# Criss-cross attention, then a Fourier-domain channel mixer and depthwise MLP

A Trainium2 kernel in Tile, and a series of changes to it. Each change is traced through the code, then its result is given.

`attention` walks a list of tasks, four H blocks and four W blocks of 32 lines per image, in a software pipeline: in iteration n block n + 1 is projected, block n is scored, and blocks n - 1 to n - 5 are finished. TensorE writes scores and products into four PSUM slots of tag `ps`, VectorE takes the maxima, ScalarE does the exponentials and most copies out of PSUM, and GpSimd, or VectorE for the last three blocks, merges the H and W results into `s.xb`. Merged blocks go to `x2`; `norm_step` then forms row sums and sums of squares in `s.t`, `inverse_root` turns them into a scale, and the scaled rows are written over the `yw` tile and stored to `xn`. `mixer` reads `x2` and `xn` back and runs the Fourier transforms and the depthwise MLP by a plan of its own. The framework orders conflicting tile accesses by semaphores, except that two TensorE instructions get queue order only, and `tc.manual_schedule` covers TensorE, ScalarE, VectorE and GpSimd in the attention loop.

## The inputs

The reference program's inputs, by name, type and shape:

~~~text
x: float32 [8, 128, 128, 64]
L0_conv_w_q: float32 [64, 8]
L0_conv_b_q: float32 [8]
L0_conv_w_k: float32 [64, 8]
L0_conv_b_k: float32 [8]
L0_conv_w_v: float32 [64, 64]
L0_conv_b_v: float32 [64]
L0_conv_gamma: float32 [1]
L1_conv_g1: float32 [64]
L1_conv_b1: float32 [64]
L1_conv_g2: float32 [64]
L1_conv_b2: float32 [64]
L1_conv_w_te: float32 [64, 128]
L1_conv_b_te: float32 [128]
L1_conv_w_fc: float32 [256, 256]
L1_conv_b_fc: float32 [256]
L1_conv_w_tp: float32 [128, 64]
L1_conv_b_tp: float32 [64]
L1_conv_w_fe: float32 [64, 128]
L1_conv_b_fe: float32 [128]
L1_conv_w_dw: float32 [3, 3, 1, 128]
L1_conv_b_dw: float32 [128]
L1_conv_w_fp: float32 [128, 64]
L1_conv_b_fp: float32 [64]
~~~

## The kernel

This version passes the check below. Parts that the changes do not touch are left out, as marked.

~~~python
from contextlib import ExitStack
import numpy as np
import concourse.bass as bass
import concourse.tile as tile
from concourse import mybir
from concourse._compat import with_exitstack
from concourse.masks import make_identity
F32 = mybir.dt.float32
BF16 = mybir.dt.bfloat16
I32 = mybir.dt.int32
AF = mybir.ActivationFunctionType
ALU = mybir.AluOpType
AX = mybir.AxisListType
PSUM = bass.MemoryType.PSUM
DRAM = bass.MemoryType.DRAM
P = 128
C = 64
D8 = 8
HID = 128
R = 32
NBLK = P // R
NEG = -1.0e30
EPS = 1e-3
GROUPS = [[0, 64]] + [list(range(k, min(k + 4, 64))) for k in range(1, 64, 4)]
PRODS = 3
BY_DMA, BY_DMA_LAST = (1, 2), 1
PERIOD, GROUP0, GROUP, BACK0, BACK, CHUNK0, CHUNK, STAY, LOADX = 262.0, 0.5, 10.2, 174.8, 4.7, 22.4, 13.9, 0.0, -10.2
CH = 8
LN = 16
def dft_tables():
    n = np.arange(P)
    kw = np.arange(64)
    ang = 2.0 * np.pi * (np.outer(n, kw) % P) / P
    rw = np.stack([np.cos(ang), -np.sin(ang)], axis=2)
    rw[:, 0, 1] = np.where(n % 2 == 0, 1.0, -1.0)
    rw = rw.reshape(P, P)
    full = 2.0 * np.pi * (np.outer(n, n) % P) / P
    cos, sin = np.cos(full), np.sin(full)
    k = np.arange(64)
    back = 2.0 * np.pi * (np.outer(k, n) % P) / P
    re = 2.0 * np.cos(back) / P
    re[0] = 1.0 / P
    im = -2.0 * np.sin(back) / P
    im[0] = np.where(n % 2 == 0, 1.0, -1.0) / P
    idw = np.concatenate([re, im], axis=0)
    out = np.concatenate([rw, cos, sin, -sin, cos / P, sin / P, -sin / P, idw], axis=1)
    return np.ascontiguousarray(out.astype(np.float32))
TBL_W = 8 * P
def border_marks():
    out = np.zeros((3, 8 + P), np.float32)
    out[0, 0:8:2] = out[1, 1:8:2] = 1.0
    out[0, 8:] = 1.0
    out[1, 8] = out[2, 7 + P] = 1.0
    return out
def inverse_root(engine, fused, s, q, t):
    e = engine
    e.tensor_tensor(t, s, s, ALU.mult)
    e.tensor_scalar(q, q, 1.0 / C, EPS, ALU.mult, ALU.add)
    if fused:
        e.scalar_tensor_tensor(out=q, in0=t, scalar=-1.0 / (C * C), in1=q, op0=ALU.mult, op1=ALU.add)
    else:
        e.tensor_scalar(t, t, -1.0 / (C * C), None, ALU.mult)
        e.tensor_tensor(q, q, t, ALU.add)
    e.tensor_scalar(s.bitcast(I32), q.bitcast(I32), -0.5, float(0x5F3759DF), ALU.mult, ALU.add)
    e.tensor_scalar(q, q, -0.5, None, ALU.mult)
    for _ in range(3):
        e.tensor_tensor(t, s, s, ALU.mult)
        e.tensor_tensor(t, t, q, ALU.mult)
        if fused:
            e.scalar_tensor_tensor(out=s, in0=t, scalar=1.5, in1=s, op0=ALU.add, op1=ALU.mult)
        else:
            e.tensor_scalar(t, t, 1.5, None, ALU.add)
            e.tensor_tensor(s, s, t, ALU.mult)
PARTS = (
    ("ident", P, P), ("wplus", P, 2 * HID), ("wminus", P, 2 * HID), ("wtp", P, C), ("wtpn", P, C), ("wfe", P, HID),
# ... lines 76 to 78 left out
MORE = (
# ... lines 80 to 82 left out
PACKED = sum(p[2] for p in PARTS)
ADDED = sum(p[2] for p in MORE)
def fields(t, parts):
    out, at = {}, 0
    for name, rows, cols in parts:
        out[name] = t[0:rows, at : at + cols]
        at += cols
    return out
def preparation(nc, pool, ps, ident, prm, marks, packed, thirds):
    (g1, b1, g2, b2, w_te, b_te, w_fc, b_fc, w_tp, b_tp, w_fe, b_fe, w_dw, b_dw, w_fp, b_fp) = prm
    HW = float(P * P)
    v, dma = nc.vector, nc.sync.dma_start
    flat = lambda: pool.tile([P, 2 * R, C + 1], F32, tag="yw", name="pk").rearrange("p r c -> p (r c)")
    tmp, pk = flat(), flat()[:, 0 : PACKED + ADDED]
    f = fields(pk, PARTS + MORE)
    at = [0]
    def cut(rows, cols):
        at[0] += cols
        return tmp[0:rows, at[0] - cols : at[0]]
    wte, wfr, wtt, cen = cut(C, HID), cut(C, HID), cut(P, C), cut(C, C)
    wfc = cut(P, 4 * HID).rearrange("p (s d) -> p s d", s=2)
    wrow = cut(P, 9 * HID).rearrange("p (t d) -> p t d", t=9)
    col, bte, bfe0, u = cut(C, 4), cut(P, 1), cut(P, 1), cut(P, 1)
    bt, rows3, cols3, fix = cut(P, 9).rearrange("p (a b) -> p a b", a=3), cut(P, 3), cut(P, 3), cut(P, 8)
    nc.gpsimd.memset(pk, 0.0)
    nc.gpsimd.memset(f["e0"][:, 0:1], HW)
    dma(out=wte, in_=w_te)
    dma(out=wfc, in_=w_fc.rearrange("(s p) d -> p s d", p=P))
    for n, w in enumerate((g1, b1, g2, b2)):
        dma(out=col[:, n : n + 1], in_=w.unsqueeze(1))
    dma(out=bte, in_=b_te.unsqueeze(1))
    dma(out=bfe0, in_=b_fe.unsqueeze(1))
    dma(out=wfr, in_=w_fe)
    dma(out=f["bfc"], in_=b_fc.rearrange("(s p) -> p s", p=P))
    dma(out=f["wtp"], in_=w_tp)
    dma(out=f["btp"], in_=b_tp.unsqueeze(0))
    dma(out=f["wdw"], in_=w_dw.rearrange("a b o d -> d (a b o)"))
    dma(out=f["bdw"], in_=b_dw.unsqueeze(1))
    dma(out=f["wfp"], in_=w_fp)
    bfp = cut(3, C)
    dma(out=bfp, in_=b_fp.unsqueeze(0).to_broadcast([3, C]))
    split = pool.tile([3, CH * C + P + 3 * C], BF16, tag="split", name="split", bufs=1)
    dma(out=wrow, in_=w_dw.rearrange("a b o d -> (o a b) d").unsqueeze(0).to_broadcast([P, 9, HID]))
    dma(out=f["mark"], in_=marks[0:2, 0:8])
    dma(out=f["line"], in_=marks[:, 8 : 8 + P])
    hold = {}
    def first():
# ... lines 130 to 136 left out
        for n in range(1, 3):
            v.scalar_tensor_tensor(
                out=row, in0=parts[:, n, :], scalar=ident[0:3, n : n + 1], in1=row, op0=ALU.mult, op1=ALU.add
            )
        v.tensor_copy(
            split[:, 0 : CH * C].rearrange("p (n c) -> p n c", n=CH), row.unsqueeze(1).to_broadcast([3, CH, C])
        )
        nc.gpsimd.memset(split[:, CH * C : CH * C + P], 1.0)
        nc.gpsimd.dma_start(out=thirds, in_=split[:, 0 : CH * C + P])
        v.tensor_copy(f["ident"], ident)
        v.tensor_scalar(cen, ident[0:C, 0:C], -1.0 / C, None, ALU.add)
        v.tensor_scalar_mul(f["wtpn"], f["wtp"], -0.5)
        v.tensor_scalar_mul(f["wtp"], f["wtp"], 0.5)
        p = hold["a"] = ps.tile([P, 8, P], F32, tag="ps", name="pa")
# ... lines 151 to 156 left out
    def second():
        p = ps.tile([P, 8, P], F32, tag="ps", name="pb")
# ... lines 159 to 167 left out
    def third():
        lo, hi = slice(0, 64), slice(64, 128)
        for name, rows, dy in (
            ("wupp", lo, 0), ("wupp", hi, 1), ("wlow", lo, 1), ("wlow", hi, 2), ("wout", lo, 2), ("wout", hi, 0)
        ):
            w = f[name].rearrange("p (t d) -> p t d", t=3)
            v.tensor_tensor(
                w[rows, :, :], wrow[rows, 3 * dy : 3 * dy + 3, :],
                f["wfe"][rows, :].unsqueeze(1).to_broadcast([64, 3, HID]), ALU.mult,
            )
        v.tensor_scalar(bt.rearrange("p a b -> p (a b)"), f["wdw"], f["bfe"], None, ALU.mult)
        v.tensor_reduce(rows3, bt, AX.X, ALU.add)
        v.tensor_reduce(cols3, bt.rearrange("p a b -> p b a"), AX.X, ALU.add)
# ... lines 181 to 186 left out
    def fourth():
        p = ps.tile([P, 8, P], F32, tag="ps", name="pc")
# ... lines 189 to 191 left out
        ends = f["ends"].rearrange("p (n d) -> p n d", n=2)
        for n, (dst, cols) in enumerate(
            ((f["side"], slice(0, 2)), (ends[:, 0, :], slice(2, 5)), (ends[:, 1, :], slice(5, 8)))
        ):
            px = p[0 : cols.stop - cols.start, 4 + n, :]
            nc.tensor.matmul(px, lhsT=fix[:, cols], rhs=ident, start=True, stop=True)
            v.tensor_copy(dst, px)
        v.tensor_copy(f["wplus"], pw)
        v.tensor_copy(f["wminus"][0:64, :], pw[0:64, :])
        v.tensor_scalar_mul(f["wminus"][64:128, :], pw[64:128, :], -1.0)
        nc.gpsimd.dma_start(out=packed, in_=pk)
    return [first, second, third, fourth]
def attention(tc, nc, x, w_q, b_q, w_k, b_k, w_v, b_v, gamma, x2, xn, prm, marks, packed, thirds):
    NB = x.shape[0]
    with ExitStack() as ctx:
        const = ctx.enter_context(tc.tile_pool(name="a_const", bufs=1))
        p2 = ctx.enter_context(tc.tile_pool(name="a_p2", bufs=2))
        p4 = ctx.enter_context(tc.tile_pool(name="a_p4", bufs=4))
        xh = ctx.enter_context(tc.tile_pool(name="a_xh", bufs=2))
        late = ctx.enter_context(tc.tile_pool(name="a_late", bufs=2))
        xw = ctx.enter_context(tc.tile_pool(name="a_xw", bufs=6))
        ps = ctx.enter_context(tc.tile_pool(name="a_ps", bufs=4, space=PSUM))
        tasks = [(b, way, blk) for b in range(NB) for way in "HW" for blk in range(NBLK)]
        loaded = {}
        def fetch(n):
            if n >= len(tasks):
                return
            b, way, blk = tasks[n]
            lo = blk * R
            if way == "H":
                xb = xh.tile([P, R, C], F32, tag="xh", name="xb")
                nc.sync.dma_start(out=xb, in_=x[b, :, lo : lo + R, :])
            else:
                xb = xw.tile([P, R, C], F32, tag="xw", name="xb")
                nc.sync.dma_start(out=xb, in_=x[b, lo : lo + R, :, :].rearrange("h w c -> w h c"))
            loaded[n] = xb
        fetch(0)
        ident = const.tile([P, P], F32, tag="ident", name="ident")
        make_identity(nc, ident)
        negb = const.tile([P, P], BF16, tag="negb", name="negb")
        nc.vector.tensor_scalar_mul(negb, ident, NEG)
        identb = const.tile([P, P], BF16, tag="identb", name="identb")
        nc.vector.tensor_copy(identb, ident)
        mleft = const.tile([P, 4, P], BF16, tag="mleft", name="mleft")
        mright = const.tile([P, 32], BF16, tag="mright", name="mright")
        for q in range(4):
            rows = slice(32 * q, 32 * q + 32)
            nc.gpsimd.dma_start(out=mright[rows, :], in_=identb[0:32, 0:32])
            for t in range(4):
                nc.gpsimd.dma_start(out=mleft[rows, t, :], in_=negb[32 * t : 32 * t + 32, :])
        wq = const.tile([P, 32], F32, tag="wq", name="wq")
        wk = const.tile([P, 32], F32, tag="wk", name="wk")
        bq = const.tile([P, 1], F32, tag="bq", name="bq")
        bk = const.tile([P, 8], F32, tag="bk", name="bk")
        wv = const.tile([P, C], F32, tag="wv", name="wv")
        bv = const.tile([P, C], F32, tag="bv", name="bv")
        gam = const.tile([P, 1], F32, tag="gam", name="gam")
        nc.gpsimd.memset(wq, 0.0)
        nc.gpsimd.memset(wk, 0.0)
        nc.gpsimd.memset(bq, 0.0)
        bk1 = const.tile([P, 1], F32, tag="bk1", name="bk1")
        nc.gpsimd.memset(bk1, 0.0)
        nc.scalar.dma_start(out=gam, in_=gamma.unsqueeze(0).to_broadcast([P, 1]))
        for s in range(2):
            nc.scalar.dma_start(out=wq[64 * s : 64 * s + 64, 0:D8], in_=w_q)
            nc.scalar.dma_start(out=wk[64 * s : 64 * s + 64, 0:D8], in_=w_k)
            nc.scalar.dma_start(out=wv[64 * s : 64 * s + 64, :], in_=w_v)
        nc.scalar.dma_start(out=bv, in_=b_v.unsqueeze(0).to_broadcast([P, C]))
        for q in range(4):
            nc.sync.dma_start(out=bq[32 * q : 32 * q + D8, :], in_=b_q.unsqueeze(1))
            nc.sync.dma_start(out=bk1[32 * q : 32 * q + D8, :], in_=b_k.unsqueeze(1))
        nc.vector.tensor_copy(bk, bk1.to_broadcast([P, 8]))
        for q in range(4):
            nc.sync.dma_start(out=bk[32 * q + D8 : 32 * q + 2 * D8, :], in_=ident[0:D8, 0:D8])
        nc.vector.tensor_scalar_mul(wv, wv, gam)
        nc.vector.tensor_scalar_mul(bv, bv, gam)
        yh = late.tile([P, P, C + 1], F32, tag="yh", name="yh", bufs=1)
        vbuf = []
        for n in range(3):
            v = const.tile([P, R, C + 1], F32, tag="v%d" % n, name="v")
# ... lines 272 to 274 left out
        for n in range(3):
            m = const.tile([P, 4, 32], F32, tag="m%d" % n, name="m")
            nc.gpsimd.memset(m, 0.0)
            mbuf.append(m)
        class Block:
            def __init__(self, n, xb):
# ... lines 281 to 284 left out
                self.qt = p2.tile([P, 8, P], F32, tag="qt", name="qt")
                self.kt = p2.tile([P, 8, P], F32, tag="kt", name="kt")
                self.att = {}
            def turn(self):
                self.xts = []
                for t in range(2):
                    tp = ps.tile([P, 8, P], F32, tag="ps", name="tp")
# ... lines 292 to 296 left out
                    xt = p4.tile([P, 8, P], F32, tag="xt", name="xt", bufs=2)
                    nc.scalar.copy(xt, tp)
                    self.xts.append(xt)
            def queries(self):
                for w_, t_ in ((wq, self.qt), (wk, self.kt)):
                    pq = ps.tile([P, 2, 4, P], F32, tag="ps", name="pq")
                    for q in range(4):
                        for s in range(2):
                            rows = slice(64 * s, 64 * s + 64)
                            nc.tensor.matmul(
                                pq[32 * q : 32 * q + 32, s, :, :], lhsT=w_[rows, :],
                                rhs=self.xts[q // 2][rows, 4 * (q % 2) : 4 * (q % 2) + 4, :],
                                start=True, stop=True,
                            )
                    dst = t_.rearrange("p (j s) w -> p s j w", s=2)
                    if w_ is wq:
                        nc.scalar.activation(dst, pq, AF.Identity, bias=bq)
                    else:
                        b_ = bk.rearrange("p (j s) -> p s j", s=2).unsqueeze(3).to_broadcast([P, 2, 4, P])
                        nc.vector.tensor_tensor(dst, pq, b_, ALU.add)
            def values(self, t):
                vps = ps.tile([P, 2, 8, C], F32, tag="ps", name="vps")
                for j in range(8):
                    for z in (slice(0, 64), slice(64, 128)):
                        for s in range(2):
                            rows = slice(64 * s, 64 * s + 64)
                            nc.tensor.matmul(
                                vps[z, s, j, :], lhsT=self.xts[t][rows, j, z], rhs=wv[rows, :], start=True, stop=True
                            )
                nc.vector.tensor_tensor(
                    self.v[:, 16 * t : 16 * t + 16, 0:C].rearrange("p (j s) c -> p s j c", s=2), vps,
                    bv.unsqueeze(1).unsqueeze(1).to_broadcast([P, 2, 8, C]), ALU.add,
                )
            def shift(self, mt):
                nc.tensor.transpose(mt, self.pad.rearrange("p q i -> p (q i)"), ident)
                nc.vector.tensor_tensor(self.qt, self.qt, mt.unsqueeze(1).to_broadcast([P, 8, P]), ALU.add)
            def attend(self, a, k, y, extra=None):
                yp = ps.tile([P, 2, 512], F32, tag="ps", name="yp")
                yq = yp[:, :, 0 : 4 * (C + 1)].rearrange("p q (j c) -> p q j c", c=C + 1)
                att = self.att.pop((a, k))
                for q in range(2):
                    for j in range(4):
                        r = 16 * k + 8 * q + 4 * a + j
                        for z in (slice(0, 64), slice(64, 128)):
                            nc.tensor.matmul(
                                yq[z, q, j, :], lhsT=att[:, q, j, z], rhs=self.v[:, r, :], start=True, stop=True
                            )
                if extra is not None:
                    extra(yp)
                dst = y.rearrange("p (k q a j) c -> p k q a j c", k=2, q=2, a=2)[:, k, :, a, :, :]
                nc.scalar.copy(dst, yq)
        def energies(a, k, new, old, masked):
            jobs = []
            if new is not None:
                e1 = ps.tile([P, 2, 4, P], F32, tag="ps", name="e1")
                jobs += [(e1, q, 2 * k + q, new.qt, new.kt, False) for q in range(2)]
            if old is not None:
                e2 = ps.tile([P, 2, 4, P], F32, tag="ps", name="e2")
                jobs += [(e2, q, 2 * (1 - k) + q, old.kt, old.qt, masked) for q in range(2)]
                if masked:
                    for t in range(4):
                        for q in range(2):
                            rows = slice(32 * (2 * (1 - k) + q), 32 * (2 * (1 - k) + q) + 32)
                            nc.tensor.matmul(
                                e2[:, q, :, 32 * t : 32 * t + 32], lhsT=mleft[rows, t, :],
                                rhs=mright[rows, :].unsqueeze(1).to_broadcast([32, 4, 32]),
                                start=t == 0, stop=False,
                            )
            for j in range(4):
                for e, q, quad, left, right, msk in jobs:
                    rows = slice(32 * quad, 32 * quad + 32)
                    nc.tensor.matmul(
                        e[:, q, j, :], lhsT=left[rows, 4 * a + j, :], rhs=right[rows, 4 * a + j, :],
                        start=not msk, stop=j == 3 or not msk,
                    )
            if new is not None:
                nc.vector.tensor_reduce(
                    new.mneg[:, 2 * k : 2 * k + 2, 4 * a : 4 * a + 4],
                    e1, AX.X, ALU.max, negate=True,
                )
            if old is not None:
                att = p4.tile([P, 2, 4, P], F32, tag="att", name="att", bufs=5)
                nc.scalar.activation(att, e2, AF.Exp)
                old.att[a, 1 - k] = att
        state = {}
        img = {}
        later = []
        class Image:
            pass
        def begin(n):
            b, way, blk = tasks[n]
            if way == "H":
                if blk == 0:
                    o = img[b] = Image()
                    o.mh = p2.tile([P, P], F32, tag="mh", name="mh")
                    o.mdt = late.tile([P, 2, P], F32, tag="mdt", name="mdt")
            state[n] = Block(n, loaded.pop(n))
        def target(n):
            b, way, blk = tasks[n]
            o = img[b]
            if way == "H":
                state[n].y = yh[:, blk * R : blk * R + R, :]
            else:
                if blk % 2 == 0:
                    o.yw = late.tile([P, 2 * R, C + 1], F32, tag="yw", name="yw")
                lo = blk % 2 * R
                state[n].yw = o.yw
                state[n].y = o.yw[:, lo : lo + R, :]
        def maximum(n):
            b, way, blk = tasks[n]
            s, o = state[n], img[b]
            cols = slice(blk * R, blk * R + R)
            if way == "H":
                nc.vector.tensor_copy(o.mh[:, cols].rearrange("p (q i) -> p q i", q=4), s.mneg)
                return
            t = s.t = late.tile([P, 5, R], F32, tag="tsm", name="tsm", bufs=4)
            nc.gpsimd.tensor_tensor(
                t[:, 0, :].rearrange("p (q i) -> p q i", q=4),
                o.mdt[:, 0, cols].rearrange("p (q i) -> p q i", q=4), s.mneg, ALU.subtract,
            )
        def across_all(n):
            b, way, blk = tasks[n]
            if way == "H" and blk == NBLK - 1:
                o = img[b]
                tp = ps.tile([P, 2, 512], F32, tag="ps", name="tpm")
                nc.tensor.transpose(tp[:, 0, 0:P], o.mh, ident)
                nc.tensor.transpose(tp[:, 1, 0:P], yh[:, :, C], ident)
                nc.scalar.copy(o.mdt, tp[:, :, 0:P])
                later.extend((lambda c0=c0: across(o, c0)) for c0 in range(0, C, 8))
        def merger(n):
            return nc.vector if n >= len(tasks) - 3 else nc.gpsimd
        def store(n):
            return nc.sync if n >= len(tasks) - 2 else nc.gpsimd
        def is_w(n):
            return 0 <= n < len(tasks) and tasks[n][1] == "W"
        def weigh(n):
            t = state[n].t
            nc.scalar.activation(t[:, 1, :], t[:, 0, :], AF.Relu)
            nc.scalar.activation(t[:, 2, :], t[:, 0, :], AF.Relu, scale=-1.0)
            nc.scalar.activation(t[:, 1:3, :], t[:, 1:3, :], AF.Exp, scale=-1.0)
        def total(n):
            b, way, blk = tasks[n]
            s = state[n]
            t, dh, dw = s.t, img[b].mdt[:, 1, blk * R : blk * R + R], s.y[:, :, C]
            nc.gpsimd.tensor_tensor(t[:, 3, :], dh, t[:, 1, :], ALU.mult)
            nc.gpsimd.tensor_tensor(t[:, 4, :], dw, t[:, 2, :], ALU.mult)
            nc.gpsimd.tensor_tensor(t[:, 0, :], t[:, 3, :], t[:, 4, :], ALU.add)
        def invert(n):
            t = state[n].t
            nc.vector.reciprocal(t[:, 0, :], t[:, 0, :])
        def combine(n):
            b, way, blk = tasks[n]
            s = state[n]
            t = s.t
            merger(n).tensor_tensor(
                t[:, 1:3, :], t[:, 1:3, :], t[:, 0, :].unsqueeze(1).to_broadcast([P, 2, R]), ALU.mult
            )
            for i in range(0, R, 8):
                xv = s.xb[:, i : i + 8, :]
                for k, part in ((1, yh[:, blk * R + i : blk * R + i + 8, 0:C]), (2, s.y[:, i : i + 8, 0:C])):
                    merger(n).tensor_tensor(
                        part, part, t[:, k, i : i + 8].unsqueeze(2).to_broadcast([P, 8, C]), ALU.mult
                    )
                    merger(n).tensor_tensor(xv, xv, part, ALU.add)
            store(n).dma_start(out=x2[b][:, blk * R : blk * R + R, :], in_=s.xb)
        def norm_step(n, part):
            m = n - 4
            if is_w(m):
                s = state[m]
                h = slice(16 * (part // 2), 16 * (part // 2) + 16)
                sq = s.y[:, h, 0:C]
                if part % 2 == 0:
                    if m >= N - 3:
                        nc.vector.tensor_tensor(sq, s.xb[:, h, :], s.xb[:, h, :], ALU.mult)
                    else:
                        nc.scalar.activation(sq, s.xb[:, h, :], AF.Square)
                    nc.vector.tensor_reduce(s.t[:, 0, h], s.xb[:, h, :], AX.X, ALU.add)
                else:
                    nc.vector.tensor_reduce(s.t[:, 1, h], sq, AX.X, ALU.add)
            m = n - 5
            if is_w(m):
                b, way, blk = tasks[m]
                s = state[m]
                r, q, t = (s.t[:, i, :] for i in range(3))
                if part == 3:
                    inverse_root(merger(m), m >= N - 3, r, q, t)
                if part == 3 and blk % 2 == 1:
                    z = s.yw.rearrange("p r c -> p (r c)")[:, 0 : 2 * R * C].rearrange("p (c r) -> p c r", c=C)
                    for o, lo in ((state[m - 1], 0), (s, R)):
                        for h in range(0, R, 8):
                            merger(m).tensor_tensor(
                                z[:, :, lo + h : lo + h + 8].rearrange("p c r -> p r c"), o.xb[:, h : h + 8, :],
                                o.t[:, 0, h : h + 8].unsqueeze(2).to_broadcast([P, 8, C]), ALU.mult,
                            )
                    (nc.sync if m >= N - 3 else nc.gpsimd).dma_start(out=xn[b][:, blk // 2, :, :], in_=z)
        def across(o, c0):
            tp = ps.tile([P, 8, P], F32, tag="ps", name="tpy")
            for c in range(8):
                nc.tensor.transpose(tp[:, c, :], yh[:, :, c0 + c], ident)
            nc.scalar.copy(yh[:, :, c0 : c0 + 8], tp.rearrange("p c h -> p h c"))
        def flush(n):
            for _ in range(n):
                if later:
                    later.pop(0)()
        fetch(1)
        prepare = preparation(nc, late, ps, ident, prm, marks, packed, thirds)
        N = len(tasks)
        E = mybir.EngineType
        with tc.manual_schedule(engines={E.PE, E.Activation, E.DVE, E.Pool}):
            for n in range(-1, N + 6):
                for m in (n + 2, n + 3):
                    if m >= 2 and m < N and (m == n + 2) == (tasks[m][1] == "H"):
                        fetch(m)
                new = old = last = None
                masked = False
                if n + 1 < N:
                    begin(n + 1)
                    new = state[n + 1]
                    new.turn()
                flush(1)
                if 0 <= n < N:
                    old = state[n]
                    masked = tasks[n][1] == "H"
                    moved = lambda yp: old.shift(yp[:, 0, 384:512])
                if 0 <= n - 1 < N:
                    last = state[n - 1]
                    last.attend(1, 1, last.y, moved if old is not None else None)
                elif old is not None:
                    moved(ps.tile([P, 2, 512], F32, tag="ps", name="mt"))
                if new is not None:
                    new.queries()
                norm_step(n, 0)
                if last is not None:
                    last.attend(1, 0, last.y)
                    across_all(n - 1)
                if old is not None:
                    maximum(n)
                if new is not None:
                    new.values(0)
                flush(1)
                norm_step(n, 1)
                if is_w(n - 2):
                    invert(n - 2)
                if new is not None or old is not None:
                    for k in range(2):
                        energies(0, k, new, old, masked)
                norm_step(n, 2)
                if is_w(n - 1):
                    weigh(n - 1)
                if new is not None:
                    new.values(1)
                if old is not None:
                    target(n)
                    old.attend(0, 1, old.y)
                    old.attend(0, 0, old.y)
                flush(1)
                if new is not None or old is not None:
                    for k in range(2):
                        energies(1, k, new, old, masked)
                if is_w(n - 1):
                    total(n - 1)
                norm_step(n, 3)
                if is_w(n - 2):
                    combine(n - 2)
                if 0 <= n < 4:
                    prepare[n]()
                state.pop(n - 7, None)
                flush(1)
def mixer(tc, nc, x2, xn, tbl, packed, thirds, out):
    NB = out.shape[0]
    with ExitStack() as ctx:
        const = ctx.enter_context(tc.tile_pool(name="m_const", bufs=1))
        big_a = ctx.enter_context(tc.tile_pool(name="m_big_a", bufs=1))
        ps_f = ctx.enter_context(tc.tile_pool(name="m_psf", bufs=2, space=PSUM))
        ps_m = ctx.enter_context(tc.tile_pool(name="m_psm", bufs=4, space=PSUM))
        tb = const.tile([P, TBL_W], F32, tag="tb", name="tb")
        nc.sync.dma_start(out=tb, in_=tbl)
        rw, cos, sin, nsin, cosn, sinn, nsinn, idw = (tb[:, P * i : P * i + P] for i in range(8))
        pk = const.tile([P, PACKED], F32, tag="pk", name="pk")
        nc.sync.dma_start(out=pk, in_=packed[:, 0:PACKED])
        bias = const.tile([3, CH * C + P], BF16, tag="bias", name="bias")
        nc.sync.dma_start(out=bias, in_=thirds)
        c = fields(pk, PARTS)
        ident, wplus, wminus, dc, bfc, wtp, wtpn, btp, e0, wfe = (
            c[n] for n in ("ident", "wplus", "wminus", "dc", "bfc", "wtp", "wtpn", "btp", "e0", "wfe")
        )
        bfe, zero, wdw, bdw, wfp = (c[n] for n in ("bfe", "zero", "wdw", "bdw", "wfp"))
        big_b = ctx.enter_context(tc.tile_pool(name="m_big_b", bufs=1))
        pf = ctx.enter_context(tc.tile_pool(name="m_pf", bufs=2))
        images_ = ctx.enter_context(tc.tile_pool(name="m_images", bufs=1))
        p2 = ctx.enter_context(tc.tile_pool(name="m_p2", bufs=2))
        top = ctx.enter_context(tc.tile_pool(name="m_top", bufs=3))
        turn = [big_a, big_b]
        def big(shape, name):
            turn.reverse()
            return turn[1].tile(shape, F32, tag="big", name=name)
        xbuf = [images_.tile([P, P, C], F32, tag="x%d" % n, name="x1") for n in range(2)]
        h2buf = [images_.tile([P, CH + 2, P + 2], F32, tag="h2%d" % n, name="h2") for n in range(3)]
        class Slot:
            def __init__(self, kind):
                self.kind, self.end = kind, None
        class Task:
            def __init__(self, engine, cost, step, after, due, mode, takes, frees, lag):
                self.engine, self.cost, self.step, self.due, self.mode = engine, cost, step, due, mode
                self.takes, self.frees, self.lag = takes, frees, lag
                self.after = [t for t in after if t is not None]
                self.end = None
        class Plan:
            SLOTS = {"mm": 4, "fc": 2, "kb4": 4, "gl": 2, "gs": 3, "f": 3, "xc": 2, "ot": 2, "xt": 2, "pr": PRODS}
            def __init__(self):
                self.tasks = []
            def add(self, engine, cost, step, after=(), due=0.0, mode=None, takes=(), frees=(), lag=0.0):
                t = Task(engine, cost, step, after, due, mode, takes, frees, lag)
                self.tasks.append(t)
                return t
# ... lines 612 to 664 left out
        class Image:
            def __init__(self, b):
                self.b, self.x = b, xbuf[b % 2]
            def load(self, n):
                h = 32 * n
                nc.sync.dma_start(out=self.x[:, h : h + 32, :], in_=x2[self.b][:, h : h + 32, :])
            def load_normed(self, n):
                if n == 0:
                    self.xn = big([P, 2, C, 64], "xn")
                c = slice(16 * n, 16 * n + 16)
                nc.sync.dma_start(out=self.xn[:, :, c, :], in_=xn[self.b][:, :, c, :])
            def along_w(self, c0):
                aps = ps_m.tile([P, 4, P], F32, tag="mm", name="aps")
# ... lines 678 to 683 left out
                return aps
            def keep_w(self, c0, aps):
                if c0 == 0:
                    self.at = big([P, P, C], "at")
                nc.scalar.copy(self.at[:, :, c0 : c0 + 4], aps.rearrange("p c k -> p k c"))
            def along_h(self, g):
                at = self.at.rearrange("p (k t) c -> p k t c", t=2)
                fps = ps_m.tile([P, 4, P], F32, tag="mm", name="fps")
# ... lines 692 to 703 left out
            def keep_h(self, g, fps):
                f = pf.tile([P, 4, P], F32, tag="f", name="f", bufs=3)
                nc.scalar.copy(f[:, 0 : len(g), :], fps[:, 0 : len(g), :])
                return f
            def channels(self, g, f, half):
                n = len(g) * P
                fv = f.rearrange("p k h -> p (k h)")[:, 0:n]
                ps = ps_f.tile([P, 2, 512], F32, tag="fc", name="fcps")
# ... lines 712 to 720 left out
            def bend(self, g, ps, half):
                n = len(g) * P
                gl = pf.tile([P, 2, 512], F32, tag="gl", name="gl", bufs=2)
                nc.scalar.activation(gl[:, :, 0:n], ps[:, :, 0:n], AF.Gelu, bias=bfc[:, half : half + 1])
                return gl
            def hermite(self, g, gl, half):
                n = len(g) * P
                gs = top.tile([P, 512], F32, tag="gs", name="gs")
# ... lines 729 to 732 left out
            def project(self, g, gr, gi):
                gps = ps_m.tile([P, 4, 2, C], F32, tag="mm", name="gps")
# ... lines 735 to 753 left out
            def keep_g(self, g, gps):
                k0, n = (0, 1) if g[0] == 0 else (g[0], len(g))
                if k0 == 0:
                    self.gt = big([P, C, 2, 64], "gt")
                nc.scalar.copy(self.gt[:, :, :, k0 : k0 + n], gps[:, 0:n, :, :].rearrange("p j t c -> p c t j"))
            def inverse_h(self, c0):
                yps = ps_m.tile([P, 4, P], F32, tag="mm", name="yps")
# ... lines 761 to 767 left out
            def keep_y(self, yps):
                ys = pf.tile([P, 4, P], F32, tag="f", name="ys", bufs=3)
                nc.scalar.copy(ys, yps)
                return ys
            def inverse_w(self, ys):
                dps = ps_m.tile([P, 4, P], F32, tag="mm", name="dps")
# ... lines 774 to 777 left out
                return dps
            def add(self, c0, dps):
                xv = self.x[:, :, c0 : c0 + 4]
                nc.vector.tensor_tensor(xv, dps.rearrange("p c h -> p h c"), xv, ALU.add)
        def norm(x, st, due, ready):
            roots = []
            for h in range(0, P, LN):
                s = Slot("kb4")
                hold = {}
                def square(h=h, hold=hold):
                    hold["sq"] = p2.tile([P, LN, C], F32, tag="kb4", name="sq", bufs=4)
                    nc.scalar.activation(hold["sq"], x()[:, h : h + LN, :], AF.Square)
                def sums(h=h, hold=hold):
                    nc.vector.tensor_reduce(st()[:, 0, h : h + LN], x()[:, h : h + LN, :], AX.X, ALU.add)
                    nc.vector.tensor_reduce(st()[:, 1, h : h + LN], hold["sq"], AX.X, ALU.add)
# ... lines 793 to 802 left out
        T = PERIOD
# ... lines 804 to 883 left out
        class Mlp:
            ring = None
            def __init__(self, b):
                self.b, self.x = b, images[b].x
                self.st = p2.tile([P, 3, P], F32, tag="st2", name="st2")
                self.xc, self.xt, self.h2, self.acc, self.pr, self.ps, self.ot = {}, {}, {}, {}, {}, {}, {}
            def scale(self, k):
                xc = self.xc[k] = p2.tile([P, CH, C], F32, tag="xc", name="xc")
                rows = slice(k * CH, k * CH + CH)
                nc.gpsimd.tensor_tensor(
                    xc, self.x[:, rows, :], self.st[:, 0, rows].unsqueeze(2).to_broadcast([P, CH, C]), ALU.mult
                )
            def extend(self):
                t = big([P, P, C], "ext").rearrange("p r c -> p (r c)")
                ext = t[:, 0:ADDED]
                nc.sync.dma_start(out=ext, in_=packed[:, PACKED : PACKED + ADDED])
                c = self.ext = fields(ext, MORE)
                for n in ("wupp", "wlow", "wout"):
                    c[n] = c[n].rearrange("p (t d) -> p t d", t=3)
                c["ends"] = c["ends"].rearrange("p (n d) -> p n d", n=2)
                c["mark"] = c["mark"].rearrange("p (j c) -> p j c", c=2)
                rest = t[:, ADDED : ADDED + 15 * (P + 2)].rearrange("p (n j w) -> p n j w", n=3, j=5)
                self.ring = [rest[:, n] for n in range(3)]
            def blank(self):
                for t in self.ring:
                    nc.gpsimd.memset(t[:, :, 0:1], 0.0)
                    nc.gpsimd.memset(t[:, :, P + 1 : P + 2], 0.0)
                nc.gpsimd.memset(self.ring[0][:, 0, 1 : P + 1], 0.0)
            def turn(self, k):
                xc = self.xc.pop(k)
                tp = self.ps["t", k] = ps_m.tile([P, 4, P], F32, tag="mm", name="tpn")
# ... lines 915 to 918 left out
            def keep_x(self, k):
                tp = self.ps.pop(("t", k))
                if self.ring is None:
                    xt = self.xt[k] = p2.tile([P, 4, P], F32, tag="xt", name="xtn")
# ... lines 923 to 928 left out
            def expand(self, k, lo, hi):
                hps = self.ps["h", k, lo] = [ps_m.tile([P, 4, P], F32, tag="mm", name="hp") for _ in range(2)]
# ... lines 931 to 934 left out
            def borders(self):
                for t in h2buf:
                    nc.gpsimd.memset(t[:, :, 0:1], 0.0)
                    nc.gpsimd.memset(t[:, :, P + 1 : P + 2], 0.0)
            def begin(self, k):
# ... lines 940 to 944 left out
                if k == P // CH:
                    nc.gpsimd.memset(h2[:, 2:3, 1 : P + 1], 0.0)
            def keep_e(self, k, lo, hi):
                h2, hps = self.h2[k], self.ps.pop(("h", k, lo))
                for s in range(2):
# ... lines 950 to 953 left out
            def lines(self, k, t):
                dy, dx = t // 3, t % 3
                return self.h2[k][:, dy : dy + (1 if k == P // CH else CH), dx : dx + P]
            def out_lines(self, k):
                return self.acc[k][:, 0 : (1 if k == P // CH else CH), :]
            def first_tap(self, k):
                self.acc[k] = p2.tile([P, CH, P], F32, tag="kb4", name="acc", bufs=4)
                nc.scalar.activation(self.out_lines(k), self.lines(k, 0), AF.Identity, bias=bdw, scale=wdw[:, 0:1])
            def product(self, k, t):
                pr = self.pr[k, t] = p2.tile([P, CH, P], F32, tag="pr", name="pr", bufs=PRODS)
                nc.scalar.activation(pr, self.lines(k, t), AF.Identity, bias=zero, scale=wdw[:, t : t + 1])
            def gather(self, k, t, to=None):
                nc.gpsimd.dma_start(
                    out=self.acc[k] if to is None else self.pr[k, to], in_=self.pr.pop((k, t)), accum_op=ALU.add
                )
            def tap(self, k, t):
                a = self.out_lines(k)
                nc.vector.scalar_tensor_tensor(
                    out=a, in0=self.lines(k, t), scalar=wdw[:, t : t + 1], in1=a, op0=ALU.mult, op1=ALU.add
                )
            def pairs(self, k, part):
                if part == 0:
                    self.ps[k] = ps_f.tile([P, 2, 4, P], F32, tag="fc", name="cps")
# ... lines 977 to 996 left out
            def last_line(self, k):
                ps = self.ps[k] = ps_f.tile([P, 2, 4, P], F32, tag="fc", name="cps")
# ... lines 999 to 1005 left out
            def rows(self, k):
                i0, i1 = (1 if k == 0 else 0), (1 if k == P // CH else CH)
                return i0, i1, k * CH - 1 + i0
            def bend(self, k):
# ... lines 1010 to 1014 left out
                acc = self.acc[k] = p2.tile([P, CH, P], F32, tag="kb4", name="acc", bufs=4)
# ... lines 1016 to 1019 left out
            def shrink(self, k):
                i0, i1, r0 = self.rows(k)
                acc = self.acc.pop(k)
                op = self.ps["o", k] = ps_m.tile([P, CH, C], F32, tag="mm", name="op")
# ... lines 1024 to 1030 left out
            def add(self, k):
                i0, i1, r0 = self.rows(k)
                ot = self.ot[k] = p2.tile([P, CH, C], F32, tag="ot", name="ot")
                nc.vector.tensor_tensor(
                    ot[:, i0:i1, :], self.ps.pop(("o", k))[:, i0:i1, :], self.x[:, r0 : r0 + i1 - i0, :], ALU.add
                )
            def store(self, k):
                i0, i1, r0 = self.rows(k)
                nc.sync.dma_start(
                    out=out[self.b, r0 : r0 + i1 - i0, :, :].rearrange("h w c -> w h c"), in_=self.ot.pop(k)[:, i0:i1, :]
                )
# ... lines 1042 to 1134 left out
        E = mybir.EngineType
# ... lines 1136 to 1141 left out
def attention_mixer_kernel(ctx: ExitStack, tc: tile.TileContext, x, w_q, b_q, w_k, b_k, w_v, b_v, gamma, *rest):
    nc = tc.nc
    *prm, tbl, marks, out = rest
    NB = x.shape[0]
    dram = ctx.enter_context(tc.tile_pool(name="dram", bufs=1, space=DRAM))
    x2 = [dram.tile([P, P, C], F32, tag="x2_%d" % b, name="x2_%d" % b) for b in range(NB)]
    xn = [dram.tile([P, 2, C, 64], F32, tag="xn_%d" % b, name="xn_%d" % b) for b in range(NB)]
    packed = dram.tile([P, PACKED + ADDED], F32, tag="packed", name="packed")
    thirds = dram.tile([3, CH * C + P], BF16, tag="thirds", name="thirds")
    attention(tc, nc, x, w_q, b_q, w_k, b_k, w_v, b_v, gamma, x2, xn, prm, marks, packed, thirds)
    mixer(tc, nc, x2, xn, tbl, packed, thirds, out)
_INS = [
# ... lines 1154 to 1158 left out
def build(inputs):
# ... lines 1160 to 1163 left out
    for name, a in named:
        a = np.ascontiguousarray(a)
        arrays[f"in_{name}_dram"] = a
        args.append(nc.dram_tensor(f"in_{name}_dram", a.shape, mybir.dt.from_np(a.dtype), kind="ExternalInput").ap())
    args.append(nc.dram_tensor("out_0_dram", inputs["x"].shape, F32, kind="ExternalOutput").ap())
# ... lines 1169 to 1171 left out
def kernel(**inputs):
    from concourse.bass_utils import run_bass_kernel_spmd
    nc, arrays = build(inputs)
    r = run_bass_kernel_spmd(nc, [arrays], core_ids=[0])
    return r.results[0]["out_0_dram"]
~~~

## The check

Each version is built for the chip and then run in the instruction-level simulator with its race detector on. The run must end, and the outputs must be finite and agree with the reference within bounds. A version can fail by a data race (a PSUM bank conflict among them), a semaphore race, a deadlock, NaN or inf, wrong values, a read of memory that it has not written, or a refusal by the build. The simulator fills memory that was never written with NaN and refuses most reads of bytes that still belong to an earlier tile. Tile gives a tile its slot at its first write; tiles of one tag take their slots in the order in which the code first writes them, while other ready work may be reordered; a deadlock over slots is found when the kernel is built.

## Change 1, to the kernel above

~~~diff
--- before.py
+++ after.py
@@ -407,7 +407,7 @@
             s, o = state[n], img[b]
             cols = slice(blk * R, blk * R + R)
             if way == "H":
-                nc.vector.tensor_copy(o.mh[:, cols].rearrange("p (q i) -> p q i", q=4), s.mneg)
+                nc.scalar.copy(o.mh[:, cols].rearrange("p (q i) -> p q i", q=4), s.mneg)
                 return
             t = s.t = late.tile([P, 5, R], F32, tag="tsm", name="tsm", bufs=4)
             nc.gpsimd.tensor_tensor(
@@ -525,7 +525,6 @@
                     moved(ps.tile([P, 2, 512], F32, tag="ps", name="mt"))
                 if new is not None:
                     new.queries()
-                norm_step(n, 0)
                 if last is not None:
                     last.attend(1, 0, last.y)
                     across_all(n - 1)
@@ -534,7 +533,6 @@
                 if new is not None:
                     new.values(0)
                 flush(1)
-                norm_step(n, 1)
                 if is_w(n - 2):
                     invert(n - 2)
                 if new is not None or old is not None:
~~~

The change moves the `o.mh` copy of `s.mneg` from the vector engine to ScalarE and drops the calls `norm_step(n, 0)` and `norm_step(n, 1)`. Two things are to be checked: whether the ScalarE copy into `o.mh` is ordered after the reductions into `s.mneg` and before the transpose in `across_all`, and whether every row of `s.t` that `inverse_root` reads holds its sum and sum of squares.

`energies` reduces into `new.mneg[:, 2 * k : 2 * k + 2, 4 * a : 4 * a + 4]`. With `a` and `k` each 0 and 1, four VectorE reductions in iteration n - 1 fill the 4 by 8 entries of block n. `maximum(n)` copies them in iteration n into 32 columns of `o.mh`; four H blocks fill 128 columns, and `across_all(n - 1)` transposes one iteration after the last of them. The framework puts a wait on both dependences whichever engine copies, so this place holds.

In `norm_step`, `h = slice(16 * (part // 2), 16 * (part // 2) + 16)`: parts 0 and 1 serve rows 0 to 15, parts 2 and 3 rows 16 to 31. Only parts 2 and 3 are still called. For rows 0 to 15, `s.t[:, 0, :]` still holds the reciprocal from `invert`, and `s.t[:, 1, :]` the H weight scaled in `combine`.

`inverse_root` reads all 32 rows and there takes weight/64 + 0.001 - reciprocal²/4096 for a variance. The bytes are written, so nothing traps; `z` scales half of all rows falsely, and `xn` carries wrong values into the mixer.

Verdict: it gives wrong values.

Result: the version gave wrong values.

~~~text
output 0 (8, 128, 128, 64): relative error 5.965e+00 (under 2e-2 is asked for); farthest at (0, 0, 0, 25): 1313.473876953125 for 87.77656555175781
~~~

## Change 2, to the kernel above

~~~diff
--- before.py
+++ after.py
@@ -525,7 +525,6 @@
                     moved(ps.tile([P, 2, 512], F32, tag="ps", name="mt"))
                 if new is not None:
                     new.queries()
-                norm_step(n, 0)
                 if last is not None:
                     last.attend(1, 0, last.y)
                     across_all(n - 1)
@@ -534,7 +533,6 @@
                 if new is not None:
                     new.values(0)
                 flush(1)
-                norm_step(n, 1)
                 if is_w(n - 2):
                     invert(n - 2)
                 if new is not None or old is not None:
~~~

The change removes the calls `norm_step(n, 0)` and `norm_step(n, 1)` from the attention loop and leaves parts 2 and 3 where they were. Two things are to be checked: whether `s.t[:, 0, :]` holds the channel sums of all 32 rows when `inverse_root` reads it, and whether `s.t[:, 1, :]` holds the sums of squares of all 32 rows by then.

The line `nc.vector.tensor_reduce(s.t[:, 0, h], s.xb[:, h, :], AX.X, ALU.add)` runs in even parts, on rows `h = slice(16 * (part // 2), 16 * (part // 2) + 16)`. Part 2 gives rows 16 to 31; rows 0 to 15 belong to part 0, which is no longer called. Their last writer is `invert`, two iterations after the block was scored, so `s.t[:, 0, 0:16]` holds the reciprocal of the softmax total and no channel sum.

The sums of squares come from `nc.vector.tensor_reduce(s.t[:, 1, h], sq, AX.X, ALU.add)` in odd parts. Part 3 covers rows 16 to 31, and part 1, for rows 0 to 15, is gone. There `s.t[:, 1, :]` keeps the H weight that `combine` multiplied by the reciprocal.

`inverse_root` then runs over all 32 rows one iteration later. For 16 of them it forms weight/64 + 0.001 - reciprocal²/4096 and takes its inverse root. Every byte was written, so no NaN stops it. `z` multiplies these rows of `o.xb` by that factor, and `xn` delivers wrongly normalised rows to the mixer in every W block.

Verdict: it gives wrong values.

Result: the version gave wrong values.

~~~text
output 0 (8, 128, 128, 64): relative error 5.965e+00 (under 2e-2 is asked for); farthest at (0, 0, 0, 25): 1313.473876953125 for 87.77657318115234
~~~

## Change 3, to the kernel above

~~~diff
--- before.py
+++ after.py
@@ -407,7 +407,7 @@
             s, o = state[n], img[b]
             cols = slice(blk * R, blk * R + R)
             if way == "H":
-                nc.vector.tensor_copy(o.mh[:, cols].rearrange("p (q i) -> p q i", q=4), s.mneg)
+                nc.scalar.copy(o.mh[:, cols].rearrange("p (q i) -> p q i", q=4), s.mneg)
                 return
             t = s.t = late.tile([P, 5, R], F32, tag="tsm", name="tsm", bufs=4)
             nc.gpsimd.tensor_tensor(
@@ -525,7 +525,6 @@
                     moved(ps.tile([P, 2, 512], F32, tag="ps", name="mt"))
                 if new is not None:
                     new.queries()
-                norm_step(n, 0)
                 if last is not None:
                     last.attend(1, 0, last.y)
                     across_all(n - 1)
@@ -534,17 +533,17 @@
                 if new is not None:
                     new.values(0)
                 flush(1)
-                norm_step(n, 1)
                 if is_w(n - 2):
                     invert(n - 2)
                 if new is not None or old is not None:
                     for k in range(2):
                         energies(0, k, new, old, masked)
-                norm_step(n, 2)
+                norm_step(n, 0)
                 if is_w(n - 1):
                     weigh(n - 1)
                 if new is not None:
                     new.values(1)
+                norm_step(n, 1)
                 if old is not None:
                     target(n)
                     old.attend(0, 1, old.y)
@@ -553,6 +552,7 @@
                 if new is not None or old is not None:
                     for k in range(2):
                         energies(1, k, new, old, masked)
+                norm_step(n, 2)
                 if is_w(n - 1):
                     total(n - 1)
                 norm_step(n, 3)
~~~

The change moves the `o.mh` copy of `s.mneg` to ScalarE and calls parts 0, 1 and 2 of `norm_step` later in each iteration. Two things are to be checked: whether each part still runs once per iteration and completes the sums in `s.t` before `inverse_root`, and whether `o.mh` is fully written from `s.mneg` before `across_all` transposes it.

After the diff the loop body calls `norm_step(n, 0)` after the first pair of `energies`, `norm_step(n, 1)` after `new.values(1)`, `norm_step(n, 2)` after the second pair and `norm_step(n, 3)` after `total`: once each, in ascending order. For block m all four run in iteration m + 4; parts 0 and 1 fill rows 0 to 15 of `s.t`, parts 2 and 3 rows 16 to 31. `inverse_root` stands under `m = n - 5` and part 3, hence in iteration m + 5. The old contents of `s.t` and `s.y` were last read by `combine` in iteration m + 2, which also wrote `s.xb` last. The parts allocate no tile, and the last accesses to `s.t`, `s.y` and `s.xb` stay in part 3 of a later iteration, so no slot changes hands differently.

Four reductions in iteration n - 1 fill the 4 by 8 entries of `s.mneg`; the ScalarE copy in iteration n reads them behind a wait that the framework inserts. It waits only on work written earlier, so no circle forms. Four H blocks write 32 columns each of `o.mh`, and `across_all(n - 1)` transposes all 128 in the iteration after the last copy, again behind a tracked dependence. Both places keep their values.

Verdict: it passes the check.

Result: the version passed the check.

## Change 4, on top of change 3

~~~diff
--- before.py
+++ after.py
@@ -459,7 +459,10 @@
                     )
                     merger(n).tensor_tensor(xv, xv, part, ALU.add)
             store(n).dma_start(out=x2[b][:, blk * R : blk * R + R, :], in_=s.xb)
+        halves = []
         def norm_step(n, part):
+            if halves:
+                halves.pop(0)()
             m = n - 4
             if is_w(m):
                 s = state[m]
@@ -482,13 +485,24 @@
                     inverse_root(merger(m), m >= N - 3, r, q, t)
                 if part == 3 and blk % 2 == 1:
                     z = s.yw.rearrange("p r c -> p (r c)")[:, 0 : 2 * R * C].rearrange("p (c r) -> p c r", c=C)
-                    for o, lo in ((state[m - 1], 0), (s, R)):
+                    for a, lo in ((state[m - 1], 0), (s, R)):
                         for h in range(0, R, 8):
                             merger(m).tensor_tensor(
-                                z[:, :, lo + h : lo + h + 8].rearrange("p c r -> p r c"), o.xb[:, h : h + 8, :],
-                                o.t[:, 0, h : h + 8].unsqueeze(2).to_broadcast([P, 8, C]), ALU.mult,
+                                z[:, :, lo + h : lo + h + 8].rearrange("p c r -> p r c"), a.xb[:, h : h + 8, :],
+                                a.t[:, 0, h : h + 8].unsqueeze(2).to_broadcast([P, 8, C]), ALU.mult,
                             )
-                    (nc.sync if m >= N - 3 else nc.gpsimd).dma_start(out=xn[b][:, blk // 2, :, :], in_=z)
+                    if blk == 1:
+                        img[b].z = z
+                    else:
+                        halves.extend((lambda c0=c0: fold(b, img[b].z, z, c0)) for c0 in range(0, C, 8))
+        def fold(b, lower, upper, c0):
+            u, d = lower[:, c0 : c0 + 8, :], upper[:, c0 : c0 + 8, :]
+            nc.vector.tensor_tensor(u, u, d, ALU.add)
+            nc.vector.scalar_tensor_tensor(out=d, in0=d, scalar=-2.0, in1=u, op0=ALU.mult, op1=ALU.add)
+            if c0 % 32 == 24:
+                c = slice(c0 - 24, c0 + 8)
+                for n, z in enumerate((lower, upper)):
+                    nc.sync.dma_start(out=xn[b][:, n, c, :], in_=z[:, c, :])
         def across(o, c0):
             tp = ps.tile([P, 8, P], F32, tag="ps", name="tpy")
             for c in range(8):
@@ -503,7 +517,7 @@
         N = len(tasks)
         E = mybir.EngineType
         with tc.manual_schedule(engines={E.PE, E.Activation, E.DVE, E.Pool}):
-            for n in range(-1, N + 6):
+            for n in range(-1, N + 7):
                 for m in (n + 2, n + 3):
                     if m >= 2 and m < N and (m == n + 2) == (tasks[m][1] == "H"):
                         fetch(m)
~~~

The change replaces the two normalised halves stored in `xn` by their sum and difference, computed in queued `fold` steps, and lengthens the loop by one iteration. Two things are to be checked: whether both `yw` tiles are released by `fold` and its stores before the next image's first write needs a slot, and whether the mixer's reads of `xn` expect sums and differences.

Tasks 4 to 7 are the W blocks of image 0, and 12 is the first W block of image 1. `norm_step(12, 3)` has m = 7, block 3, and queues eight folds, popped one per `norm_step` call in iterations 13 and 14. The last stores follow `c0` = 56, so both slots of tag `yw` belong to image 0 until then. Yet in iteration 12 `target(12)` makes a third `yw`, and `old.attend(0, 1, old.y)` first writes it by `nc.scalar.copy(dst, yq)`.

The four engines keep written order under `tc.manual_schedule`, so ScalarE stops at that copy. TensorE goes on: two `yp`, one `tpy` from `flush(1)` and `e1` take all four `ps` slots. The first three are read by ScalarE copies at or behind the stop. `e1` needs `j` up to 3, but at `j` = 0 the matmuls into `e2` need a fifth slot. VectorE waits at the reduction of `e1`, ahead of the folds, without which `yw` is not released. The circle is closed.

The mixer is untouched and still takes the two planes as halves, so sums would also be misread; the build stops first.

Verdict: it deadlocks.

Result: the version deadlocked.

~~~text
DeadlockException: Deadlock detected!
Tile xb_5479 (needed by I-5480, InstDMACopy from kernel.py::223) is waiting for a slot of tag 'xh' of pool 'a_xh' (bufs=2); all of that tag's slots are held by xb_4858, xb_5178.
Tile yw_4405 (needed by I-4423, InstTensorCopy from kernel.py::347) is waiting for a slot of tag 'yw' (without tag= or offset=, a tile's tag is its name) of pool 'a_late' (bufs=2); all of that tag's slots are held by yw_1815, yw_2442.
Tile e2_4453 (needed by I-4456, InstMatmult from kernel.py::368) is waiting for a slot of tag 'ps' of pool 'a_ps' (bufs=4); all of that tag's slots are held by e1_4452, tpy_4442, yp_4406, yp_4424.
[cut]
~~~
